# A change to a kernel

A Trainium2 kernel in raw Bass. Each change is traced through the code before it is run; then its result is given, and at the end why.

## The inputs

From the reference program:

~~~python
kernel_name = 'mk_adj_resnorm_d2_adj_r2_02f29c'
~~~

The reference program's inputs, by name, type and shape:

~~~text
x: float32 [4096, 256]
adj: float32 [4096, 4096]
L0_gnn_W: float32 [256, 256]
L0_gnn_b: float32 [256]
L1_gnn_ptr: int32 [33]
L1_gnn_Wq: float32 [256, 256]
L1_gnn_bq: float32 [256]
L1_gnn_Wk: float32 [256, 256]
L1_gnn_bk: float32 [256]
L1_gnn_Wv: float32 [256, 256]
L1_gnn_bv: float32 [256]
~~~

## The kernel

This version passes the check below. Parts that the changes do not touch are left out, as marked.

~~~python
import concourse.bass as bass
from concourse import mybir
from contextlib import ExitStack
def gnn_then_graph_attention(nc, x, adj, W0, b0, ptr, Wq, bq, Wk, bk, Wv, bv, out):
    F32, F32R, BF16, I32 = mybir.dt.float32, mybir.dt.float32r, mybir.dt.bfloat16, mybir.dt.int32
    ALU, ACT, AX = mybir.AluOpType, mybir.ActivationFunctionType, mybir.AxisListType
    P = 128
    N, F = x.shape
    NPTR = ptr.shape[0]
    GRAPH = 2048 // (NPTR - 1)
    KT = F // P
    RT = N // P
    ST = 8
    NS = RT // ST
    CW = 512
    NC = N // CW
    JT = CW // P
    SLOTS = 4
    DT = (NPTR - 1) * GRAPH // P
    DN = N - DT * P
    DC = DN // CW
    PAIRS = DT // 2
    assert DT == RT // 2 and 2 * GRAPH == P
    SCALE = float(F) ** -0.5
    EPS = 1e-5
    OUTSIDE = 1e30
    NEG = -1e6
    BLOCKS = (2, 3, 0, 1)
    adj_chunks = adj.rearrange("(s t p) (c w) -> s c p t w", t=ST, p=P, w=CW)
    x_tiles = x.rearrange("(t p) f -> p t f", p=P)
    out_tiles = out.rearrange("(t p) f -> t p f", p=P)
# ... lines 32 to 41 stand in the diff
    with ctx:
        def sem(name):
            return ctx.enter_context(nc.semaphore(name))
# ... lines 45 to 49 left out
        identb = sb("identb", [P, P], BF16)
        zerob = sb("zerob", [P, CW], BF16)
        degp = sb("degp", [P, RT, NS], F32)
        deg = sb("deg", [P, RT], F32)
        rdeg = sb("rdeg", [P, RT], F32)
        least = sb("least", [P, RT, NC], F32)
        zpart = sb("zpart", [P, RT, NC], F32)
        ebias = sb("ebias", [P, SLOTS, ST], F32)
# ... lines 58 to 70 left out
        ps = ctx.enter_context(nc.psum_tensor("ps", [P, 8, 512], F32))
# ... lines 72 to 74 left out
        adjb = sb1("adjb", [P, SLOTS, ST, CW], F32)
        anat = sb1("anat", [P, 2, ST, CW], BF16)
        at = sb1("at", [P, JT, ST * P], F32R)
# ... lines 78 to 129 left out
        again = adjb[:, 0, :, :].rearrange("p t w -> p (t w)").rearrange("p (t f) -> p t f", f=F)
# ... lines 131 to 168 left out
        lnt = sbl("lnt", [P, 6, RT], F32)
        lnb.close()
# ... lines 171 to 177 stand in the diff
        xt_done = sem("xt_done")
        xt_hi_ready = sem("xt_hi_ready")
        xt_lo_ready = sem("xt_lo_ready")
        hid_done = sem("hid_done")
        hsum_ready = sem("hsum_ready")
        hid_hi_ready = sem("hid_hi_ready")
        hid_lo_ready = sem("hid_lo_ready")
        slot_loaded = [sem(f"slot_loaded{q}") for q in range(SLOTS)]
        a_ready = sem("a_ready")
        a_used = sem("a_used")
        t_done = sem("t_done")
        at_ready = [sem(f"at_ready{j}") for j in range(JT)]
        mm_done = sem("mm_done")
        acc_free = sem("acc_free")
# ... lines 192 to 194 left out
        deg_ready = sem("deg_ready")
# ... lines 196 to 237 left out
        outside_cleared = sem("outside_cleared")
        masked = sem("masked")
        least_ready = sem("least_ready")
        ebias_ready = sem("ebias_ready")
        outside_done = sem("outside_done")
        again_loaded = sem("again_loaded")
# ... lines 244 to 246 left out
        d_res = sem("d_res")
        d_bn = sem("d_bn")
        pool_step = sem("pool_step")
        d_rstd = sem("d_rstd")
# ... lines 251 to 256 stand in the diff
        vd_ps = sem("vd_ps")
        vd_hi_ready = sem("vd_hi_ready")
# ... lines 259 to 314 left out
        DG = DT // 4
# ... lines 316 to 319 left out
        def small_stat(name, u=None):
            at_ = 32 + 2 * ("mx", "t", "m", "bias", "dm", "out", "zs", "z", "rz").index(name)
            return tiny[:, at_:at_ + 2] if u is None else tiny[:, at_ + u:at_ + u + 1]
        rstd_d, shift_d = tiny[:, 50:66], tiny[:, 66:82]
        rstd_s, shift_s = tiny[:, 82:84], tiny[:, 84:86]
# ... lines 325 to 336 stand in the diff
                sp.dma_start(bq_in, bq.rearrange("(k p) -> p k", p=P)).then_inc(weights_loaded, 16)
                sp.dma_start(bk_in, bk.rearrange("(k p) -> p k", p=P)).then_inc(weights_loaded, 16)
                sp.dma_start(ptr_in, ptr[:, None]).then_inc(weights_loaded, 16)
            sp.dma_start(bvs[:], bv[None, :].to_broadcast((P, F))).then_inc(weights_loaded, 16)
            for s in range(NS):
                for n in range(NC):
                    k = NC * s + n
                    if k >= SLOTS:
                        before = divmod(k - SLOTS, NC)
                        sp.wait_ge(a_ready, k - SLOTS + 1)
                        if has_outside(*before):
                            sp.wait_ge(outside_done, outside_count(*before))
# ... lines 349 to 355 stand in the diff
                outside_all = outside_count(NS - 1, NC - 1)
                sp.wait_ge(outside_done, outside_all - 3)
                sp.dma_start(again, x_tiles[:, DT:RT, :]).then_inc(again_loaded, 16)
                sp.wait_ge(outside_done, outside_all - 2)
                sp.dma_start(xs_again[:], x_tiles[:, 0:DT, :]).then_inc(small_again_loaded, 16)
                sp.wait_ge(outside_done, outside_all)
                def load_dense(i, e):
                    sp.dma_start(adjd[:, e, :], adj_rows[i + DT, :, DT * P:N]).then_inc(adjd_loaded[e], 16)
# ... lines 364 to 389 left out
            with sp.Else():
                sp.wait_ge(mm_done, JT * NC * NS)
                sp.dma_start(xre[:], x_tiles).then_inc(xre_loaded, 16)
# ... lines 393 to 409 left out
        def _(pool):
            nc.gpsimd.memset(ident[:], 0.0).then_inc(ident_zeroed, 1)
            nc.gpsimd.memset(zerob[:], 0.0).then_inc(ident_zeroed, 1)
            nc.gpsimd.memset(ones_in, 1.0).then_inc(ones_ready, 1)
            nc.gpsimd.iota(ptr_want, pattern=[[0, 1]], base=0, channel_multiplier=GRAPH).then_inc(ones_ready, 1)
            pool.wait_ge(ident_zeroed, 2)
            nc.gpsimd.affine_select(out=ident[:], in_=ident[:], compare_op=ALU.not_equal, fill=1.0, base=0,
                                    pattern=[[-1, P]], channel_multiplier=1).then_inc(ident_ready, 1)
            nc.gpsimd.memset(least[:], OUTSIDE).then_inc(outside_cleared, 1)
            nc.gpsimd.memset(zpart[:], 0.0).then_inc(outside_cleared, 1)
            for q, value in enumerate((float(F // 4) ** 0.5, F * EPS, float(F) ** 0.5, -0.5)):
                last = nc.gpsimd.memset(consts[:, q, :], value)
# ... lines 422 to 435 stand in the diff
                pool.wait_ge(consts_ready, 1)
                half_d, f_eps, root_f, minus_half = (consts[:, q, :] for q in range(4))
                def reciprocal_std(group, par, n, stats, rstd, shift, ready):
                    d, v, mean = (q[:, 0:n] for q in scratch[par])
# ... lines 440 to 446 left out
                    tt(v, stats[:, :, 2], stats[:, :, 5], ALU.add)
                    link(tt(mean, stats[:, :, 1], stats[:, :, 4], ALU.add))
                    tt(d, d, half_d[:, 0:n], ALU.mult)
                    tt(v, v, f_eps[:, 0:n], ALU.add)
                    link(tt(mean, mean, minus_half[:, 0:n], ALU.mult))
                    link(tt(d, d, d, ALU.mult))
                    link(tt(v, v, d, ALU.add))
                    link(tt(rstd, v, minus_half[:, 0:n], ALU.pow))
                    link(tt(rstd, rstd, root_f[:, 0:n], ALU.mult))
                    tt(shift, mean, rstd, ALU.mult).then_inc(ready, 1)
                def mask_small(m):
                    pool.wait_ge(sadj_loaded, 32 * m + 32)
# ... lines 459 to 464 stand in the diff
                                   shift_d[:, 4 * g:4 * g + 4], d_rstd)
                pool.wait_ge(outside_done, outside_count(NS - 1, NC - 1))
                nc.gpsimd.memset(cross[:], 0.0).then_inc(cross_ready, 1)
                pool.wait_ge(cross_ready, 1)
                nc.gpsimd.memset(cross[0:GRAPH, :, GRAPH:P], -OUTSIDE)
                nc.gpsimd.memset(cross[GRAPH:P, :, 0:GRAPH], -OUTSIDE).then_inc(cross_ready, 1)
# ... lines 471 to 476 left out
                def results_std(m, group, par):
                    pool.wait_ge(bn_ready, 4 * m + 4)
                    reciprocal_std(group, par, 4, bn[:, 18:22, :], rstd_r, shift_r, rstd_ready)
# ... lines 480 to 487 left out
                with pool.Fori(1, PAIRS - 1) as m:
                    body(m)
# ... lines 490 to 495 stand in the diff
        @block.tensor
        def _(pe):
# ... lines 498 to 500 left out
            def product(out_, passes, stationary, moving):
                for i, (a, b, k) in enumerate(passes):
                    last = nc.tensor.matmul(out_, stationary(a, k), moving(b, k), start=(i == 0), stop=(i == len(passes) - 1))
# ... lines 504 to 511 stand in the diff
                    for q in range(4):
# ... lines 513 to 515 left out
            def hidden(g):
# ... lines 517 to 521 left out
                for q in range(4):
                    bank, col = hid_bank(g, q)
                    product(ps[:, bank, col:col + F], hi_lo_passes(((xT_hi, xT_lo), (w0_hi, w0_lo))),
                            lambda xt, k: xt[:, g % 2, k, q * P:(q + 1) * P],
                            lambda w, k: w[:, k, :]).then_inc(hid_done, 1)
            def weights():
# ... lines 528 to 531 left out
                for m in range(KT):
                    cols = slice(m * P, (m + 1) * P)
# ... lines 534 to 538 left out
                for m in range(KT):
                    cols = slice(m * P, (m + 1) * P)
# ... lines 541 to 556 left out
            def transposes(k, par, j):
                pe.wait_ge(a_ready, k + 1)
                for t in range(ST):
# ... lines 560 to 607 stand in the diff
                        for q in range(4):
                            last = nc.tensor.transpose(ps[:, 4 + 2 * (g % 2) + k, q * P:(q + 1) * P],
                                                       y[:, DT + 4 * g + q, k * P:(k + 1) * P], ident[:])
# ... lines 611 to 625 left out
                def dense_scores(m, e, first):
                    pe.wait_ge(t_lo, m + 1)
                    for c in range(DC):
# ... lines 629 to 635 left out
                        if first and not e:
                            pe.wait_ge(vd_free, DT - 3 + c)
# ... lines 638 to 691 left out
                def small_pv(m):
                    pe.wait_ge(spt_lo, m + 1)
                    for u in range(2):
                        cols = slice(u * P, (u + 1) * P)
# ... lines 696 to 821 left out
        def _(act):
# ... lines 823 to 825 left out
            nc.scalar.copy(identb[:], ident[:]).then_inc(identb_ready, 1)
            def xt_hi(g):
                for k in range(KT):
                    act.wait_ge(xt_done, 2 * g + k + 1)
                    if g >= 2:
                        act.wait_ge(hid_done, 4 * (g - 1))
# ... lines 832 to 844 left out
            def evacuate(s, n, j):
                k = NC * s + n
                act.wait_ge(t_done, JT * k + j + 1)
# ... lines 848 to 854 stand in the diff
                if tiles[0] == 0:
                    act.wait_ge(ebias_ready, outside_count(s, n))
                for t in tiles:
                    row = ST * BLOCKS[s] + t
                    w = adjb[:, n % SLOTS, t, :]
                    last = nc.scalar.activation(w, w, ACT.Exp, scale=2 * NEG,
# ... lines 861 to 870 stand in the diff
            act.wait_ge(outside_cleared, 2)
            for s in range(NS):
                for n in range(NC):
                    evacuate(s, n, 0)
                    outside(s, n, range(0, 3))
                    evacuate(s, n, 1)
                    if s >= 1 and n == 0:
                        evacuate(s, n, 2)
                        take_sums(s - 1)
                    outside(s, n, range(3, 6))
                    if not (s >= 1 and n == 0):
                        evacuate(s, n, 2)
                    outside(s, n, range(6, ST))
            act.wait_ge(branch_ready, 1)
            flag = act.value_load(irregular[0:1, 0:1], min_val=0, max_val=1)
            with act.If(flag == 0):
                def normalise_dense(g):
                    act.wait_ge(d_rstd, g + 1)
                    for q in range(4):
                        t = 4 * g + q
                        nc.scalar.activation(y[:, DT + t, :], y[:, DT + t, :], ACT.Identity, scale=rstd_d[:, t:t + 1],
                                             bias=shift_d[:, t:t + 1]).then_inc(d_x, 1)
# ... lines 893 to 910 left out
                def exp_dense(i, e, c):
                    if c == 0:
                        act.wait_ge(max_step, 3 * i + 3)
                    cols = scd[:, e, c * CW:(c + 1) * CW]
                    nc.scalar.activation(cols, cols, ACT.Exp, bias=dense_stat(e, "bias"),
                                         accum_out=dense_stat(e, "z4")[:, c:c + 1]).then_inc(probs, 1)
                def exp_outside(i, e):
                    nc.scalar.activation(dense_stat(e, "out"), dense_stat(e, "m"), ACT.Exp, scale=-1.0,
                                         bias=mout[:, bass.ds(i + DT, 1)]).then_inc(out_exp, 1)
# ... lines 920 to 941 left out
                def small_exp(m):
                    act.wait_ge(smax_step, 4 * m + 4)
                    for u in range(2):
                        nc.scalar.activation(sp_[:, u, :], sp_[:, u, :], ACT.Exp, scale=2.0, bias=small_stat("bias", u),
                                             accum_out=small_stat("zs", u)).then_inc(sprobs, 1)
# ... lines 947 to 953 left out
                def body(m, first=False, last=False):
# ... lines 955 to 976 left out
                    for c in range(DC):
                        exp_dense(2 * m + 1, 1, c)
                    exp_outside(2 * m + 1, 1)
                    pt_split(2 * m, 2)
# ... lines 981 to 990 stand in the diff
                value_dense(0)
                split_dense(2)
# ... lines 993 to 999 left out
                with act.Fori(1, PAIRS - 1) as m:
                    body(m)
                body(PAIRS - 1, last=True)
                for c in range(DC):
# ... lines 1004 to 1010 stand in the diff
                for m in range(KT):
# ... lines 1012 to 1021 left out
                with act.Fori(0, RT) as i:
# ... lines 1023 to 1027 left out
                    nc.scalar.activation(sc[:], sc[:], ACT.Exp, bias=stat[:, 0:1], accum_out=stat[:, 1:2]).then_inc(g_exp, 1)
                    for c in range(NC):
                        act.wait_ge(g_pt_ps, NC * i + c + 1)
                        nc.scalar.copy(pT[:, JT * c:JT * (c + 1), :], ps[:, c, :].rearrange("p (t w) -> p t w", w=P)).then_inc(g_pt, 1)
# ... lines 1032 to 1034 left out
        def _(dve):
            dve.wait_ge(w0_split, 1)
            nc.vector.tensor_tensor(w0_lo[:], w0f, w0_hi[:].bitcast(F32), ALU.subtract).then_inc(w0_split, 1)
            def xt_lo(g):
                for k in range(KT):
                    dve.wait_ge(xt_hi_ready, 2 * g + k + 1)
                    if g >= 2:
                        dve.wait_ge(hid_done, 4 * (g - 1))
                    nc.vector.tensor_tensor(xT_lo[:, g % 2, k, :], ps[:, 2 * (g % 2) + k, :],
                                            xT_hi[:, g % 2, k, :].bitcast(F32), ALU.subtract).then_inc(xt_lo_ready, 1)
            def weights_products_and_ptr():
                dve.wait_ge(weights_loaded, 16 * 7)
                dve.wait_ge(ones_ready, 2)
                nc.vector.tensor_tensor(bb_in, bq_in, bk_in, ALU.mult).then_inc(weights_products, 1)
# ... lines 1049 to 1053 left out
                nc.vector.tensor_tensor(ptr_d, ptr_f, ptr_f, ALU.mult).then_inc(ptr_far, 1)
            xt_lo(0)
            for g in range(RT // 4):
# ... lines 1057 to 1060 left out
                for h in range(2):
                    bank, _ = hid_bank(g, 2 * h)
                    dve.wait_ge(hid_done, 4 * g + 2 * h + 2)
                    if g >= 1:
                        dve.wait_ge(hid_lo_ready, 2 * g + h - 1)
                    nc.vector.tensor_tensor(hsum[:, 2 * h:2 * h + 2, :], ps[:, bank, :].rearrange("p (t f) -> p t f", f=F),
                                            b0b[:, None, :].to_broadcast((P, 2, F)), ALU.add).then_inc(hsum_ready, 1)
                for h in range(2):
                    t = 4 * g + 2 * h
# ... lines 1070 to 1075 stand in the diff
                                               g_hi[:, m, :].bitcast(F32), ALU.mult, ALU.subtract)
                nc.vector.tensor_tensor(wv_lo[:, m, 0:F], ps[:, 1, m * F:(m + 1) * F], wv_hi[:, m, 0:F].bitcast(F32), ALU.subtract)
            nc.vector.memset(wv_hi[:, :, F + 1].bitcast(F32), 0.0)
            nc.vector.memset(wv_lo[:, :, F + 1].bitcast(F32), 0.0)
            nc.vector.tensor_scalar(gv[:], wcols[:, 0:KT], 0.5, None, ALU.mult)
            nc.vector.tensor_scalar(bqbk[:], wcols[:, 4:5], 1.0, None, ALU.mult)
            nc.vector.tensor_scalar(irregular[:], ps[0:1, 2, 5:6], 1.0, None, ALU.min).then_inc(branch_ready, 1)
# ... lines 1083 to 1133 stand in the diff
                stt, tt, ts = nc.vector.scalar_tensor_tensor, nc.vector.tensor_tensor, nc.vector.tensor_scalar
                def dense_residual(g):
# ... lines 1136 to 1144 stand in the diff
                    for q in range(4):
                        t = 4 * g + q
                        ts(y[:, DT + t, :], y[:, DT + t, :], rstd_d[:, t:t + 1], shift_d[:, t:t + 1],
                           ALU.mult, ALU.add).then_inc(d_x_first, 1)
                def split_dense(g):
                    for k in range(KT):
                        dve.wait_ge(xd_hi_ready, 2 * g + k + 1)
                        cols = slice(g * CW, (g + 1) * CW)
                        tt(xd_lo[:, k, cols], ps[:, 4 + 2 * (g % 2) + k, :], xd_hi[:, k, cols].bitcast(F32),
                           ALU.subtract).then_inc(xd_lo_ready, 1)
                def value_dense(g):
                    for q in range(4):
# ... lines 1157 to 1159 left out
                        tt(cd[:, t:t + 1], ps[:, q, F:F + 1], bqbk[:], ALU.add).then_inc(vd_free, 1)
# ... lines 1161 to 1166 left out
                def make_scores(i, e, m, between=None):
                    dve.wait_ge(adjd_loaded[e], 16 * m + 16)
                    for c in range(DC):
                        cols = slice(c * CW, (c + 1) * CW)
                        dve.wait_ge(s_ps, 4 * i + c + 1)
                        nc.vector.memset(settled[:, c:c + 1], 0.0)
                        nc.vector.tensor_tensor_reduce(out=scd[:, e, cols], in0=ps[:, c, :], in1=adjd[:, e, cols], scale=2.0,
                                                       scalar=-3e38, op0=ALU.add, op1=ALU.max,
                                                       accum_out=dense_stat(e, "mx4")[:, c:c + 1]).then_inc(scores, 1)
# ... lines 1176 to 1179 left out
                    nc.vector.reduce_max(dense_stat(e, "mx"), dense_stat(e, "mx4"), AX.X).then_inc(max_step, 1)
                    dve.wait_ge(max_step, 3 * i + 1)
                    ts(dense_stat(e, "m"), dense_stat(e, "mx"), c_i, mout[:, bass.ds(i + DT, 1)], ALU.add, ALU.max).then_inc(max_step, 1)
# ... lines 1183 to 1187 left out
                def sums_dense(j, e):
                    dve.wait_ge(out_exp, j + 1)
                    nc.vector.reduce_sum(dense_stat(e, "zs"), dense_stat(e, "z4"), AX.X).then_inc(z_step, 1)
# ... lines 1191 to 1251 left out
                def finish_small(m):
                    dve.wait_ge(sout_exp, m + 1)
                    tt(small_stat("z"), small_stat("out"), zout[:, bass.ds(2 * m, 2)], ALU.mult).then_inc(sz_step, 1)
                    dve.wait_ge(sz_step, 3 * m + 1)
                    tt(small_stat("z"), small_stat("z"), small_stat("zs"), ALU.add).then_inc(sz_step, 1)
                    dve.wait_ge(sz_step, 3 * m + 2)
                    nc.vector.reciprocal(small_stat("rz"), small_stat("z")).then_inc(sz_step, 1)
                    dve.wait_ge(spv_done, m + 1)
                    dve.wait_ge(normed, 4 * m + 4)
                    for u in range(2):
                        stt(res[:, 2 + u, :], bvs[:], small_stat("zs", u), ps[:, 7, u * F:(u + 1) * F], ALU.mult, ALU.add).then_inc(res_s, 1)
                    dve.wait_ge(sz_step, 3 * m + 3)
                    dve.wait_ge(xs_kept, 2 * m + 2)
                    for u in range(2):
                        dve.wait_ge(res_s, 2 * m + u + 1)
                        stt(res[:, 2 + u, :], res[:, 2 + u, :], small_stat("rz", u), y[:, 2 * m + u, :], ALU.mult, ALU.add).then_inc(so_step, 1)
                def body(m, first=False, last=False):
# ... lines 1269 to 1290 left out
                        small_residual(m + 1)
                    split_pt(2 * m, 3)
                    small_split_pt(m)
                    sums_dense(2 * m, 0)
                    finish_dense(2 * m, 0)
                for j in range(JT):
                    dve.wait_ge(at_ready[j], NC * NS - 2)
                nc.vector.reduce_sum(deg[:, DT:RT], degp[:, DT:RT, :], AX.X).then_inc(deg_ready, 1)
                dve.wait_ge(deg_ready, 1)
                nc.vector.reciprocal(rdeg[:, DT:RT], deg[:, DT:RT]).then_inc(deg_ready, 1)
# ... lines 1301 to 1315 stand in the diff
                ts(mout, lowest, 2 * NEG, None, ALU.mult).then_inc(mout_step, 1)
                tt(least[:], least[:], lowest[:, :, None].to_broadcast((P, RT, NC)), ALU.subtract).then_inc(mout_step, 1)
                dve.wait_ge(acc_free, 4 * NS)
                for j in range(JT):
                    dve.wait_ge(at_ready[j], NC * NS)
                nc.vector.reduce_sum(deg[:, 0:DT], degp[:, 0:DT, :], AX.X).then_inc(small_deg_ready, 1)
                dve.wait_ge(small_deg_ready, 1)
                nc.vector.reciprocal(rdeg[:, 0:DT], deg[:, 0:DT]).then_inc(small_deg_ready, 1)
# ... lines 1324 to 1330 left out
                tt(zpart[:], zpart[:], least[:], ALU.mult).then_inc(mout_step, 1)
                dve.wait_ge(mout_step, 4)
                nc.vector.reduce_sum(zout, zpart[:], AX.X).then_inc(mout_step, 1)
# ... lines 1334 to 1336 left out
                dve.wait_ge(vd_free, DT)
# ... lines 1338 to 1343 left out
                for c in range(DC):
# ... lines 1345 to 1348 left out
            with dve.Else():
                evacuate(NS - 1, NC - 2)
                evacuate(NS - 1, NC - 1)
                for j in range(JT):
                    dve.wait_ge(at_ready[j], NC * NS)
                nc.vector.reduce_sum(deg[:], degp[:], AX.X).then_inc(deg_ready, 1)
# ... lines 1355 to 1361 stand in the diff
                    nc.vector.scalar_tensor_tensor(y[:, t, :], y[:, t, :], rdeg[:, bass.ds(t, 1)], xre[:, t, :],
                                                   ALU.mult, ALU.add).then_inc(y_raw, 1)
# ... lines 1364 to 1368 left out
                nc.vector.tensor_tensor(m2, bst[:, :, 2], bst[:, :, 5], ALU.add)
                nc.vector.tensor_tensor(mean, bst[:, :, 1], bst[:, :, 4], ALU.add).then_inc(ln, 1)
                dve.wait_ge(ln, 1)
                nc.vector.tensor_scalar(m2, m2, 1.0 / F, EPS, ALU.mult, ALU.add)
                nc.vector.tensor_scalar(mean, mean, 0.5, None, ALU.mult)
                nc.vector.scalar_tensor_tensor(d, d, 0.25, d, ALU.mult, ALU.mult).then_inc(ln, 1)
                dve.wait_ge(ln, 2)
                nc.vector.tensor_tensor(var, d, m2, ALU.add).then_inc(ln, 1)
                dve.wait_ge(std_ready, 1)
                nc.vector.reciprocal(rsd, sd).then_inc(ln, 1)
                dve.wait_ge(ln, 4)
                nc.vector.tensor_tensor(rsd, rsd, var, ALU.mult).then_inc(ln, 1)
                dve.wait_ge(ln, 5)
                nc.vector.tensor_tensor(rsd, rsd, sd, ALU.add).then_inc(ln, 1)
                dve.wait_ge(ln, 6)
                nc.vector.tensor_scalar(rsd, rsd, 0.5, None, ALU.mult).then_inc(ln, 1)
                dve.wait_ge(ln, 7)
                nc.vector.reciprocal(rsd, rsd).then_inc(ln, 1)
                dve.wait_ge(ln, 8)
                with dve.Fori(0, RT) as t:
                    nc.vector.tensor_scalar(y[:, t, :], y[:, t, :], lnt[:, 4, bass.ds(t, 1)], lnt[:, 5, bass.ds(t, 1)],
                                            ALU.subtract, ALU.mult).then_inc(xn_ready, 1)
                dve.wait_ge(g_loaded, 16 * 7)
                dve.wait_ge(xn_ready, RT)
                nc.vector.tensor_tensor(bkc2[:], bqc[:], bkc[:], ALU.mult).then_inc(g_bb, 1)
# ... lines 1394 to 1403 left out
                for t in range(RT):
                    dve.wait_ge(g_v_ps, t + 1)
                    nc.vector.tensor_tensor(v[:, t, :], ps[:, 2 + t % 2, 0:F + 1], gbv[:], ALU.add).then_inc(g_v, 1)
# ... lines 1407 to 1413 left out
                with dve.Fori(0, RT) as i:
# ... lines 1415 to 1421 left out
                    for c in range(NC):
                        cols = slice(c * CW, (c + 1) * CW)
# ... lines 1424 to 1462 left out
~~~

## The check

Each version is built for the chip and then run in the instruction-level simulator with its race detector on. The run must end, and the outputs must be finite and agree with the reference within bounds. A version can fail by a data race, a semaphore race, a deadlock, NaN or inf, wrong values, a read of memory that it has not written, or a refusal by the build. The simulator fills memory that was never written with NaN and refuses most reads of bytes that still belong to an earlier tile.

## Change 1, to the kernel above

~~~diff
--- before.py
+++ after.py
@@ -32,10 +32,10 @@
     out_pairs = out.rearrange("(m e p) f -> m p e f", e=2, p=P)
     adj_rows = adj.rearrange("(t p) j -> t p j", p=P)
     adj_blocks = adj.rearrange("(t p) (u q) -> t u p q", p=P, q=P)
-    def column_chunk(s, n):
-        return (n + (2 if isinstance(s, int) and BLOCKS[s] == 1 else 0)) & (NC - 1)
+    def column_chunk(n):
+        return (n + NC - DC) & (NC - 1)
     def has_outside(s, n):
-        return BLOCKS[s] < 2 or n < NC - DC
+        return BLOCKS[s] < 2 or n >= DC
     def outside_count(s, n):
         return sum(has_outside(a, b) for a in range(NS) for b in range(NC) if (a, b) <= (s, n))
     ctx = ExitStack()
@@ -171,7 +171,7 @@
         ident_ready = sem("ident_ready")
         identb_ready = sem("identb_ready")
         ident_zeroed = sem("ident_zeroed")
-        x_loaded = [sem(f"x_loaded{q}") for q in range(4)]
+        x_loaded = [sem(f"x_loaded{q}") for q in range(5)]
         w0_loaded = sem("w0_loaded")
         w0_hi_ready = sem("w0_hi_ready")
         w0_split = sem("w0_split")
@@ -251,6 +251,9 @@
         d_x_first = sem("d_x_first")
         d_x = sem("d_x")
         small_deg_ready = sem("small_deg_ready")
+        sums_done = sem("sums_done")
+        d_res_pool = sem("d_res_pool")
+        d_scaled = sem("d_scaled")
         xd_ps = sem("xd_ps")
         xd_hi_ready = sem("xd_hi_ready")
         xd_lo_ready = sem("xd_lo_ready")
@@ -325,12 +328,13 @@
         rstd_r, shift_r = tiny[:, 86:90], tiny[:, 90:94]
         scratch = [[tiny[:, 94 + 12 * par + 4 * q:98 + 12 * par + 4 * q] for q in range(3)] for par in range(2)]
         mout, zout, cd, cs, lowest = rowc[:, 0:RT], rowc[:, RT:2 * RT], rowc[:, 64:80], rowc[:, 80:82], rowc[:, 96:96 + RT]
+        x_parts = ((0, 1), (1, 2), (2, 4), (4, 6), (6, 8))
         @block.sync
         def _(sp):
             sp.dma_start(w0f, W0.rearrange("(k p) f -> p k f", p=P)).then_inc(w0_loaded, 16)
             sp.dma_start(b0b, b0[None, :].to_broadcast((P, F))).then_inc(w0_loaded, 16)
-            for q in range(4):
-                sp.dma_start(y[:, ST * q:ST * (q + 1), :], x_tiles[:, ST * q:ST * (q + 1), :]).then_inc(x_loaded[q], 16)
+            for q, (a, z) in enumerate(x_parts):
+                sp.dma_start(y[:, 4 * a:4 * z, :], x_tiles[:, 4 * a:4 * z, :]).then_inc(x_loaded[q], 16)
             for w, dram in ((wq_in, Wq), (wk_in, Wk), (wv_in, Wv)):
                 sp.dma_start(w, dram.rearrange("(k p) f -> p k f", p=P)).then_inc(weights_loaded, 16)
             with nc.allow_non_contiguous_dma("short columns"):
@@ -349,7 +353,7 @@
                     if k == SLOTS - 1:
                         sp.wait_ge(weights_split, 2)
                         sp.wait_ge(branch_ready, 1)
-                    sp.dma_start(adjb[:, n % SLOTS], adj_chunks[BLOCKS[s], column_chunk(s, n)]).then_inc(slot_loaded[n % SLOTS], 16)
+                    sp.dma_start(adjb[:, n % SLOTS], adj_chunks[BLOCKS[s], column_chunk(n)]).then_inc(slot_loaded[n % SLOTS], 16)
             sp.wait_ge(branch_ready, 1)
             flag = sp.value_load(irregular[0:1, 0:1], min_val=0, max_val=1)
             with sp.If(flag == 0):
@@ -422,14 +426,17 @@
             last.then_inc(consts_ready, 1)
             pool.wait_ge(slot_loaded[0], 16)
             nc.gpsimd.tensor_scalar(anat[:, 0], adjb[:, 0], 0.0, 1.0, ALU.is_equal, ALU.is_lt).then_inc(a_ready, 1)
-            for s in (BLOCKS.index(0), BLOCKS.index(1)):
-                for n in range(2):
-                    pool.wait_ge(a_ready, NC * s + n + 1)
-                    for h in range(2):
-                        rows, w = slice(h * GRAPH, (h + 1) * GRAPH), adjb[h * GRAPH:(h + 1) * GRAPH, n]
-                        for q in range(JT):
-                            last = nc.gpsimd.memset(w[:, JT * n + q, q * P + h * GRAPH:q * P + (h + 1) * GRAPH], OUTSIDE)
-                    last.then_inc(masked, 1)
+            def mask_diagonal(i):
+                s, n = BLOCKS.index(i // 2), DC + i
+                pool.wait_ge(a_ready, NC * s + n + 1)
+                for h in range(2):
+                    rows = slice(h * GRAPH, (h + 1) * GRAPH)
+                    for q in range(JT):
+                        cols = slice(q * P + h * GRAPH, q * P + (h + 1) * GRAPH)
+                        last = nc.gpsimd.memset(adjb[rows, n % SLOTS, JT * (i % 2) + q, cols], OUTSIDE)
+                last.then_inc(masked, 1)
+            for i in range(3):
+                mask_diagonal(i)
             pool.wait_ge(branch_ready, 1)
             flag = pool.value_load(irregular[0:1, 0:1], min_val=0, max_val=1)
             with pool.If(flag == 0):
@@ -459,6 +466,15 @@
                     if not (isinstance(m, int) and m == 0):
                         pool.wait_ge(sscores, m)
                     nc.gpsimd.tensor_tensor(sadjm[:], sadj[:], cross[:], ALU.add).then_inc(sadj_masked, 1)
+                pool.wait_ge(deg_ready, 2)
+                pool.wait_ge(again_loaded, 16)
+                for t in range(8):
+                    if t == 4:
+                        mask_diagonal(3)
+                    y_t = y[:, DT + t, :]
+                    nc.gpsimd.tensor_scalar(y_t, y_t, rdeg[:, DT + t:DT + t + 1], None, ALU.mult).then_inc(d_scaled, 1)
+                    pool.wait_ge(d_scaled, t + 1)
+                    nc.gpsimd.tensor_tensor(y_t, y_t, again[:, t, :], ALU.add).then_inc(d_res_pool, 1)
                 for g in range(DG):
                     pool.wait_ge(d_bn, 4 * g + 4)
                     reciprocal_std(g, g % 2, 4, bn[:, 4 * g:4 * g + 4, :], rstd_d[:, 4 * g:4 * g + 4],
@@ -490,6 +506,7 @@
                 body(PAIRS - 1, last=True)
                 results_std(PAIRS - 1, DG + 2 * PAIRS - 1, 1)
             with pool.Else():
+                mask_diagonal(3)
                 pool.wait_ge(xn_ready, RT)
                 nc.gpsimd.memset(ones[:], 1.0).then_inc(g_ones, 1)
                 nc.gpsimd.iota(iota[0:NPTR, :], pattern=[[1, N]], base=0, channel_multiplier=0).then_inc(g_iota, 1)
@@ -504,8 +521,9 @@
                 return last
             pe.wait_ge(ident_ready, 1)
             def transpose_x(g):
-                if g % 2 == 0:
-                    pe.wait_ge(x_loaded[g // 2], 16)
+                for q, (a, _) in enumerate(x_parts):
+                    if a == g:
+                        pe.wait_ge(x_loaded[q], 16)
                 if g >= 2:
                     pe.wait_ge(xt_lo_ready, 2 * (g - 1))
                 for k in range(KT):
@@ -560,48 +578,57 @@
                     last = nc.tensor.transpose(ps[:, 4 + j, :].bitcast(BF16)[:, t * P:(t + 1) * P],
                                                anat[:, par, t, j * P:(j + 1) * P], identb[:])
                 last.then_inc(t_done, 1)
-            def products(k, c, j):
+            def clear_sums(bank):
+                nc.tensor.matmul(ps[:, bank, :], identb[:], zerob[:], start=True, stop=True, skip_group_check=True)
+            def products(k, c, j, clear=None, done=False):
                 pe.wait_ge(at_ready[j], k + 1)
                 for t in range(ST):
+                    if clear and t % 2 == 0:
+                        clear(t // 2)
                     for half in range(2):
                         last = nc.tensor.matmul(ps[:, t // 2, (t % 2) * F:(t % 2 + 1) * F],
                                                 at[:, j, t * P:(t + 1) * P],
                                                 hid[:, JT * c + j, half * F:(half + 1) * F],
                                                 start=False, stop=False, skip_group_check=True)
+                    if done and t in (1, 3, 5):
+                        last.then_inc(sums_done, 1)
                 last.then_inc(mm_done, 1)
-            def clear_sums():
-                for b in range(4):
-                    nc.tensor.matmul(ps[:, b, :], identb[:], zerob[:], start=True, stop=True, skip_group_check=True)
-            def chunk(s, n, par, ahead=True):
+            def chunk(s, n, par, ahead=True, clear=None, done=False):
                 for j in range(JT):
-                    products(NC * s + n, column_chunk(s, n), j)
+                    products(NC * s + n, column_chunk(n), j, clear=clear if j == 0 else None,
+                             done=done and j == JT - 1)
                     if ahead:
                         transposes(NC * s + n + 1, 1 - par, j)
             for j in range(JT):
                 transposes(0, 0, j)
             pe.wait_ge(weights_split, 2)
-            clear_sums()
             pe.wait_ge(hid_lo_ready, RT // 2)
-            with pe.Fori(0, NS - 1) as s:
-                with pe.Fori(0, NC, 2) as n:
+            def row_block(s, clear, last=False):
+                chunk(s, 0, 0, clear=clear)
+                chunk(s, 1, 1)
+                with pe.Fori(2, NC - 2, 2) as n:
                     chunk(s, n, 0)
                     chunk(s, n + 1, 1)
-                pe.wait_ge(acc_free, 4 * (s + 1))
-                clear_sums()
-            with pe.Fori(0, NC - 2, 2) as n:
-                chunk(NS - 1, n, 0)
-                chunk(NS - 1, n + 1, 1)
-            chunk(NS - 1, NC - 2, 0)
-            chunk(NS - 1, NC - 1, 1, ahead=False)
+                chunk(s, NC - 2, 0)
+                chunk(s, NC - 1, 1, ahead=not last, done=True)
+            def clear_after(s):
+                def clear(bank):
+                    pe.wait_ge(acc_free, 4 * s - 3 + bank)
+                    clear_sums(bank)
+                return clear
+            row_block(0, clear_sums)
+            with pe.Fori(1, NS - 1) as s:
+                row_block(s, clear_after(s))
+            row_block(NS - 1, clear_after(NS - 1), last=True)
             pe.wait_ge(branch_ready, 1)
             flag = pe.value_load(irregular[0:1, 0:1], min_val=0, max_val=1)
             with pe.If(flag == 0):
                 dense_x = (xd_hi, xd_lo)
                 def transpose_dense(g):
-                    if g < 2:
+                    if g < 3:
                         pe.wait_ge(d_x_first, 4 * g + 4)
                     else:
-                        pe.wait_ge(d_x, 4 * g - 4)
+                        pe.wait_ge(d_x, 4)
                     for k in range(KT):
                         if g >= 2:
                             pe.wait_ge(xd_lo_ready, 2 * (g - 2) + k + 1)
@@ -848,7 +875,7 @@
                 if k >= 1:
                     act.wait_ge(mm_done, JT * (k - 1) + j + 1)
                 nc.scalar.activation(at[:, j, :], ps[:, 4 + j, :].bitcast(BF16), ACT.Copy,
-                                     accum_out=degp[:, JT * column_chunk(s, n) + j, s:s + 1]).then_inc(at_ready[j], 1)
+                                     accum_out=degp[:, JT * column_chunk(n) + j, s:s + 1]).then_inc(at_ready[j], 1)
             def outside(s, n, tiles):
                 if not has_outside(s, n):
                     return
@@ -861,10 +888,13 @@
                                                 bias=ebias[:, n % SLOTS, t:t + 1], accum_out=zpart[:, row, n:n + 1])
                 if tiles[-1] == ST - 1:
                     last.then_inc(outside_done, 1)
-            def take_sums(s):
-                act.wait_ge(mm_done, JT * NC * (s + 1))
+            def take_sums(s, banks=range(4)):
                 row = ST * BLOCKS[s]
-                for b in (0, 2):
+                for b in banks:
+                    if b < 3:
+                        act.wait_ge(sums_done, 3 * s + b + 1)
+                    else:
+                        act.wait_ge(mm_done, JT * NC * (s + 1))
                     nc.scalar.copy(y[:, row + 2 * b:row + 2 * b + 2, :],
                                    ps[:, b, :].rearrange("p (t f) -> p t f", f=F)).then_inc(acc_free, 1)
             act.wait_ge(hid_done, RT)
@@ -981,10 +1011,9 @@
                     small_exp(m)
                     pt_split(2 * m, 3)
                     small_pt_split(m)
+                take_sums(NS - 1, (0, 2))
                 split_dense(0)
-                take_sums(NS - 1)
                 split_dense(1)
-                normalise_dense(2)
                 normalise_dense(3)
                 act.wait_ge(mout_step, 3)
                 nc.scalar.activation(least[:], least[:], ACT.Exp, scale=2 * NEG).then_inc(mout_exp, 1)
@@ -1004,7 +1033,7 @@
                     pt_split(2 * PAIRS - 1, c)
                 normalise_results(PAIRS - 1)
             with act.Else():
-                take_sums(NS - 1)
+                take_sums(NS - 1, (0, 2))
                 act.wait_ge(ln, 3)
                 nc.scalar.activation(lnt[:, 3, :], lnt[:, 2, :], ACT.Sqrt).then_inc(std_ready, 1)
                 act.wait_ge(g_wps, 1)
@@ -1070,6 +1099,43 @@
                     dve.wait_ge(hid_hi_ready, 2 * g + h + 1)
                     nc.vector.tensor_tensor(hid[:, t:t + 2, F:2 * F], hsum[:, 2 * h:2 * h + 2, :],
                                             hid[:, t:t + 2, 0:F].bitcast(F32), ALU.subtract).then_inc(hid_lo_ready, 1)
+            def make_a(s, n):
+                k = NC * s + n
+                dve.wait_ge(slot_loaded[n % SLOTS], 16 * (k // SLOTS + 1))
+                if k == 1:
+                    dve.wait_ge(a_ready, 1)
+                if k >= 2:
+                    dve.wait_ge(t_done, JT * (k - 1))
+                nc.vector.tensor_scalar(anat[:, n % 2], adjb[:, n % SLOTS], 0.0, None, ALU.not_equal).then_inc(a_ready, 1)
+            def outside(s, n):
+                if not has_outside(s, n):
+                    return
+                if BLOCKS[s] < 2 and column_chunk(n) // 2 == BLOCKS[s]:
+                    dve.wait_ge(masked, column_chunk(n) + 1)
+                rows = slice(ST * BLOCKS[s], ST * (BLOCKS[s] + 1))
+                nc.vector.tensor_reduce(least[:, rows, n], adjb[:, n % SLOTS], AX.X, ALU.min).then_inc(least_ready, 1)
+                dve.wait_ge(least_ready, outside_count(s, n))
+                nc.vector.tensor_scalar(ebias[:, n % SLOTS, :], least[:, rows, n], -2 * NEG, None, ALU.mult).then_inc(ebias_ready, 1)
+            def evacuate(s, n):
+                k, j = NC * s + n, JT - 1
+                dve.wait_ge(t_done, JT * k + j + 1)
+                if k >= 1:
+                    dve.wait_ge(mm_done, JT * (k - 1) + j + 1)
+                nc.vector.tensor_scalar(at[:, j, :], ps[:, 4 + j, :].bitcast(BF16), 1.0, None, ALU.mult, ALU.add,
+                                        accum_out=degp[:, JT * column_chunk(n) + j, s:s + 1]).then_inc(at_ready[j], 1)
+            def take_last_sums():
+                row = ST * BLOCKS[NS - 1]
+                for b in (1, 3):
+                    if b == 1:
+                        dve.wait_ge(sums_done, 3 * NS - 1)
+                    else:
+                        dve.wait_ge(mm_done, JT * NC * NS)
+                    nc.vector.tensor_copy(y[:, row + 2 * b:row + 2 * b + 2, :],
+                                          ps[:, b, :].rearrange("p (t f) -> p t f", f=F)).then_inc(acc_free, 1)
+            dve.wait_ge(hid_done, RT)
+            dve.wait_ge(hid_lo_ready, RT // 2)
+            dve.wait_ge(outside_cleared, 2)
+            make_a(0, 1)
             dve.wait_ge(weights_hi, 1)
             for m in range(KT):
                 nc.vector.scalar_tensor_tensor(g_lo[:, m, :], ps[:, 0, m * F:(m + 1) * F], SCALE / 2,
@@ -1083,51 +1149,13 @@
             nc.vector.tensor_copy(wv_hi[:, :, F], wcols[:, KT:2 * KT]).then_inc(weights_split, 1)
             dve.wait_ge(weights_split, 1)
             nc.vector.tensor_tensor(wv_lo[:, :, F], wcols[:, KT:2 * KT], wv_hi[:, :, F].bitcast(F32), ALU.subtract).then_inc(weights_split, 1)
-            def make_a(s, n):
-                k = NC * s + n
-                dve.wait_ge(slot_loaded[n % SLOTS], 16 * (k // SLOTS + 1))
-                if k == 1:
-                    dve.wait_ge(a_ready, 1)
-                if k >= 2:
-                    dve.wait_ge(t_done, JT * (k - 1))
-                nc.vector.tensor_scalar(anat[:, n % 2], adjb[:, n % SLOTS], 0.0, None, ALU.not_equal).then_inc(a_ready, 1)
-            def outside(s, n):
-                if not has_outside(s, n):
-                    return
-                if BLOCKS[s] < 2 and n < 2:
-                    dve.wait_ge(masked, 2 * (s - BLOCKS.index(0)) + n + 1)
-                rows = slice(ST * BLOCKS[s], ST * (BLOCKS[s] + 1))
-                nc.vector.tensor_reduce(least[:, rows, n], adjb[:, n % SLOTS], AX.X, ALU.min).then_inc(least_ready, 1)
-                dve.wait_ge(least_ready, outside_count(s, n))
-                nc.vector.tensor_scalar(ebias[:, n % SLOTS, :], least[:, rows, n], -2 * NEG, None, ALU.mult).then_inc(ebias_ready, 1)
-            def evacuate(s, n):
-                k, j = NC * s + n, JT - 1
-                dve.wait_ge(t_done, JT * k + j + 1)
-                if k >= 1:
-                    dve.wait_ge(mm_done, JT * (k - 1) + j + 1)
-                nc.vector.tensor_scalar(at[:, j, :], ps[:, 4 + j, :].bitcast(BF16), 1.0, None, ALU.mult, ALU.add,
-                                        accum_out=degp[:, JT * column_chunk(s, n) + j, s:s + 1]).then_inc(at_ready[j], 1)
-            def take_sums(s):
-                dve.wait_ge(mm_done, JT * NC * (s + 1))
-                row = ST * BLOCKS[s]
-                for b in (1, 3):
-                    nc.vector.tensor_copy(y[:, row + 2 * b:row + 2 * b + 2, :],
-                                          ps[:, b, :].rearrange("p (t f) -> p t f", f=F)).then_inc(acc_free, 1)
-            dve.wait_ge(outside_cleared, 2)
             for s in range(NS):
                 for n in range(NC):
                     k = NC * s + n
                     if k >= 2:
                         evacuate(*divmod(k - 2, NC))
-                    if s >= 1 and n == 2:
-                        take_sums(s - 1)
-                    if k >= 1:
                         make_a(s, n)
-                    if k == 1:
-                        dve.wait_ge(slot_loaded[0], 16)
-                        outside(0, 0)
-                    if k >= 1:
-                        outside(s, n)
+                    outside(s, n)
             dve.wait_ge(branch_ready, 1)
             flag = dve.value_load(irregular[0:1, 0:1], min_val=0, max_val=1)
             with dve.If(flag == 0):
@@ -1136,9 +1164,13 @@
                     for q in range(4):
                         t = DT + 4 * g + q
                         stt(y[:, t, :], y[:, t, :], rdeg[:, t:t + 1], again[:, 4 * g + q, :], ALU.mult, ALU.add).then_inc(d_res, 1)
+                def dense_stats(g):
                     for q in range(4):
                         t = 4 * g + q
-                        dve.wait_ge(d_res, t + 1)
+                        if g < 2:
+                            dve.wait_ge(d_res_pool, t + 1)
+                        else:
+                            dve.wait_ge(d_res, t - 7)
                         nc.vector.bn_stats(bn[:, t, :], y[:, DT + t, :]).then_inc(d_bn, 1)
                 def normalise_dense(g):
                     dve.wait_ge(d_rstd, g + 1)
@@ -1301,15 +1333,18 @@
                 dve.wait_ge(deg_ready, 2)
                 dve.wait_ge(again_loaded, 16)
                 evacuate(NS - 1, NC - 2)
-                dense_residual(0)
-                dense_residual(1)
+                dense_stats(0)
+                dense_stats(1)
+                dense_residual(2)
+                dense_stats(2)
                 normalise_dense(0)
                 evacuate(NS - 1, NC - 1)
-                dense_residual(2)
                 normalise_dense(1)
                 dense_residual(3)
+                dense_stats(3)
+                normalise_dense(2)
+                take_last_sums()
                 split_dense(0)
-                take_sums(NS - 1)
                 split_dense(1)
                 nc.vector.tensor_reduce(lowest, least[:], AX.X, ALU.min).then_inc(mout_step, 1)
                 dve.wait_ge(mout_step, 1)
@@ -1355,7 +1390,7 @@
                 dve.wait_ge(deg_ready, 1)
                 nc.vector.reciprocal(rdeg[:], deg[:]).then_inc(deg_ready, 1)
                 dve.wait_ge(deg_ready, 2)
-                take_sums(NS - 1)
+                take_last_sums()
                 dve.wait_ge(acc_free, 4 * NS)
                 dve.wait_ge(xre_loaded, 16)
                 with dve.Fori(0, RT) as t:
~~~

### Trace

1. The diff, hunk by hunk.
 - `column_chunk(n)` drops `s` and rotates by NC − DC. `has_outside` becomes `n >= DC` for dense rows.
 - `x_loaded` grows to 5; new semaphores are `sums_done`, `d_res_pool` and `d_scaled`.
 - `x_parts` has five loads into `y`; the adjacency load uses the new chunk.
 - Pool: `mask_diagonal(i)` writes `adjb` and increments `masked`. Three calls stand before the branch. The fourth sits inside `If`, at `t == 4` of a new loop over `y`, `rdeg`, `again`, and at the head of `Else`.
 - PE: `transpose_x` waits by part. Clears of banks 0 to 3 become per bank, `sums_done` is added, row blocks are restructured, and the `transpose_dense` waits change.
 - ACT: `degp` column, `take_sums` over banks, order at the tail, `normalise_dense(2)` removed.
 - DVE: helper definitions move up, `make_a(0, 1)` moves up, and the loop loses its mid-block `take_sums`. The tail splits residuals from `dense_stats` and adds `take_last_sums`.

2. Sizes. `DT == RT // 2`, ST = 8 and four blocks give RT = 32, N = 4096, NC = 8, DT = 16, GRAPH = 64, DC = 4, NS = 4. BLOCKS = (2, 3, 0, 1).

3. Chunk numbering. Are dense rows still split rightly? `column_chunk` maps n = 0..3 to 4..7, the dense columns, and n = 4..7 to 0..3. `has_outside` for blocks 2 and 3 is n ≥ 4, so the outside columns are chunks 0..3. Counts after each s are 4, 8, 16, 24. `degp` columns are 4·chunk + j at both writers, and `hid` uses the same chunk. These agree.

4. x loads. Parts begin at g = 0, 1, 2, 4, 6, and PE waits on the part whose `a == g`. Part 2 covers `y[:, 8:16]`, needed at g = 2 and 3. Every tile is waited for before its transpose.

5. Which diagonals are masked? i = 0: s = 2, n = 4, slot 0. i = 1: s = 2, n = 5, slot 1. i = 2: s = 3, n = 6, slot 2. i = 3: s = 3, n = 7, slot 3. Tile `JT * (i % 2) + q` within block i // 2 is global tile 4i + q, and chunk i holds those columns. The memsets hit the right squares. Each call first waits `a_ready` for k + 1 (21, 22, 31, 32), so the 0/1 matrix is taken from unmasked data.

6. The consumer of `masked`. DVE `outside(s, n)` waits `dve.wait_ge(masked, column_chunk(n) + 1)` if the chunk's half equals the block. At (2,4) it needs 1, at (2,5) 2, at (3,6) 3, at (3,7) 4. Each call adds exactly one, on its last memset. The first three come before Pool's `branch_ready` wait, so they depend only on `a_ready` and earlier Pool work.

7. Who supplies the fourth? With flag 0, Pool runs `pool.wait_ge(deg_ready, 2)`, then `pool.wait_ge(again_loaded, 16)`, then four tiles of scale and add, and only then `mask_diagonal(3)`. So masked = 4 lies behind deg_ready = 2. `again_loaded` alone is reachable: sync needs `outside_done` ≥ 21, which is (3,4). The question is where `deg_ready` rises.

8. `deg_ready` is incremented on DVE by `nc.vector.reduce_sum(deg[:, DT:RT], ...)` and then by the reciprocal of `rdeg[:, DT:RT]`. Both are inside `dve.If(flag == 0)`. DVE reaches that only after `for s in range(NS): for n in range(NC):` has ended, and its last body calls `outside(3, 7)`. There `BLOCKS[3]` = 1 and `column_chunk(7) // 2` = 1, so it waits masked ≥ 4. The `dve.wait_ge(deg_ready, 1)` between the two increments numbers them 1 and 2, leaving no room for an earlier increment elsewhere.

9. The cycle by hand at the last trip k = 31: DVE does `evacuate(3, 5)`, then `make_a(3, 7)`, and a_ready reaches 32. It stops with masked = 3, needing 4. Pool has done i = 0, 1, 2, passed the branch, and stops with deg_ready = 0, needing 2. Each engine's stream is in order, so neither passes its wait. ACT stops at `ebias_ready` for (3,7). PE stops for lack of `at_ready[3]`, whose last two evacuations stand after DVE's loop. Nothing timed can break this.

10. Does flag 1 matter? In `Else`, Pool calls `mask_diagonal(3)` at once and the cycle is absent. The flag comes from `ptr` compared with multiples of GRAPH; GRAPH is derived from 2048 // (NPTR − 1) as the expected layout, so drawn inputs most likely give 0. The generator is not printed.

11. Something met earlier? PSUM clears first. `row_block(0, clear_sums)` clears bank t // 2 before t = 0, 2, 4, 6, with start over all 128 partitions and 512 columns; the products follow in PE order. For s = 1 the wait is `acc_free` ≥ 1 + bank. ACT evacuates banks 0..3 in order with one increment each, so bank b has been read. At s = 3 the base is 9, matching 8 earlier increments.

12. `sums_done`: in the last chunk's j = 3, t = 1, 3, 5 increment after banks 0, 1, 2 are finished. ACT waits 3s + b + 1, and bank 3 waits `mm_done`. While ACT reads bank 0, PE writes banks 1 to 3, which are different banks. DVE's 3·NS − 1 = 11 is bank 1 at s = 3. No collision is found.

13. Could ACT and PE lock at a row block start? `take_sums(s - 1)` comes after `evacuate(s, 0, 2)`, whose transposes are issued ahead in chunk (s−1, 7). The final products there need DVE's evacuation of (s−1, 7), done at k = 8s + 1 after `outside(s, 0)`. That one needs only earlier work, such as ACT's earlier Exps. It advances.

14. Moved `make_a(0, 1)`: it writes `anat[:, 1]` from slot 1 after `hid_done`, `hid_lo_ready`, `slot_loaded[1]` and `a_ready` ≥ 1. Aliases of `anat` are in left-out lines. `a_ready` still rises in order.

15. The tail: `dense_stats(0)` and `(1)` wait `d_res_pool` t + 1 up to 8. Groups 2 and 3 wait `d_res` t − 7, 1 to 8. `d_x` receives four increments from ACT's group 3, and PE waits 4 for g = 3. Pool's scale and add are separated by `d_scaled`, with operands in SBUF. These counts hold, but they are never reached with flag 0.

16. Weighing. The wait ring DVE `masked` ≥ 4 → Pool `mask_diagonal(3)` → `deg_ready` ≥ 2 → DVE's code after the loop is certain on every schedule of the regular branch. Nothing found precedes it. The forecast is a hang near the end of the adjacency pass; the only ways out would be an irregular input or a race in unseen aliases met first.

Verdict before the run: it deadlocks (chance of passing: 3 in 100).

### Result

The version deadlocked.

~~~text
DeadlockException: Deadlock detected!
simulate(): machine quiescent with 48 timeline(s) still parked — deadlock:
  core 0 I-165: parked on SemWait { wait: SyncWait { sync_type: semaphore, id: 181, ant_name: Some("outside_done"), wait_mode: sem_ge_imm, wait_value: Some(24), wait_reg: None }, receive_overhead_ns: 0 }
  core 0 I-3216: parked on SemWait { wait: SyncWait { sync_type: semaphore, id: 128, ant_name: Some("at_ready3"), wait_mode: sem_ge_imm, wait_value: Some(31), wait_reg: None }, receive_overhead_ns: 29 }
~~~

## Trying a fix

Step 9 already found this ring. The message fits it: `at_ready3` awaited at 31 needs DVE's `evacuate(3, 6)` after its loop, and `outside_done` awaited at 24 needs `outside(3, 7)`. The fourth mask must precede Pool's wait for `deg_ready`; `Else` already has it first.

~~~diff
--- before.py
+++ after.py
@@ -467,9 +467,8 @@
                         pool.wait_ge(sscores, m)
                     nc.gpsimd.tensor_tensor(sadjm[:], sadj[:], cross[:], ALU.add).then_inc(sadj_masked, 1)
+                mask_diagonal(3)
                 pool.wait_ge(deg_ready, 2)
                 pool.wait_ge(again_loaded, 16)
                 for t in range(8):
-                    if t == 4:
-                        mask_diagonal(3)
                     y_t = y[:, DT + t, :]
                     nc.gpsimd.tensor_scalar(y_t, y_t, rdeg[:, DT + t:DT + t + 1], None, ALU.mult).then_inc(d_scaled, 1)
~~~

`mask_diagonal(3)` now waits only for `a_ready` at 32, which `make_a(3, 7)` supplies before DVE asks for `masked` at 4. DVE can then leave its loop and raise `deg_ready`, so Pool's eight residual tiles follow. No count or buffer changes. The remaining risk is a second fault in the tail, which the deadlock hid: the statistics, `take_last_sums` or an alias in left-out lines. The printed counts there agree, so a pass is likely. Chance of passing: 84 in 100.

The patched version passed the check.

The patched version's pass confirms that the ring is gone and that the tail's waits complete on this input; it was not run on a chip. The move cures the fault and adds no wait. It gives up placing the fourth mask between Pool's tiles. All eight tiles follow DVE's loop, as the first four did in the failing version, because they wait for `deg_ready` at 2. Moving the mask is not the only way to break the ring: the dense column sums are complete once chunk (3, 3) is evacuated, so `rdeg[:, DT:RT]` could be computed in DVE's loop, ahead of `outside(3, 7)`. With `deg_ready` raised there, the waits on it in `Else` would have to be recounted.

## Why change 1 failed

The rule comes from the code: on engines that run in order, a wait must not depend on an increment behind itself. Before the change all four mask calls stood ahead of Pool's branch and waited on nothing from after DVE's loop. The debugging page of the Trainium skill, "Debugging Trainium Hangs", names an unsatisfiable set of waits as a cause of hangs, so a chip would hang too (not run).

The trace in hindsight. The forecast of a deadlock was right. Step 9 decided it, built on steps 6 to 8. Step 8's "leaving no room for an earlier increment elsewhere" is an inference about left-out lines; the deadlock supports it. Step 10 guessed the flag to be 0. The result supports that: among the printed lines a wait for 24 on `outside_done` stands only in the flag 0 branches, since the slot reload waits go up to 20, at (3, 3). Step 14's doubt about aliases of `anat` and step 15's counts were not tested to the end by the failing version; the patched version, which keeps both, passed the check, so neither hid a second fault on this input.

To carry over. When the producer of an increment is moved behind a wait, find the increments that this wait needs. Check that none of them lies after the consumer of the moved increment in that engine's program order, or depends on that consumer through the waits of other engines.
